# A change to a kernel

A Trainium2 kernel in raw Bass for eight cores. Each change is traced through the code before it is run; then its result is given, and at the end why.

## The inputs

From the reference program:

~~~python
kernel_name = 'mk_seq_preln_d1_jaxref_4096_1a0668'
def setup_inputs(seed: int = 0):
    np.random.seed(seed)
    _w = jnp.asarray
    def _L0_attn_setup():
        import jax, jax.numpy as jnp
        import numpy as np
        H = 4096
        D = H // 4
        key = jax.random.key(seed)
        k1, k2, k3, k4, k5 = jax.random.split(key, 5)
        x = jax.random.normal(k1, (4, 4096, H), dtype=jnp.float32)
        s_in = 1.0 / np.sqrt(H)
        Wqkv = jax.random.normal(k2, (H, 3 * D), dtype=jnp.float32) * s_in
        bqkv = jax.random.normal(k3, (3 * D,), dtype=jnp.float32) * 0.01
        Wo = jax.random.normal(k4, (D, H), dtype=jnp.float32) * (1.0 / np.sqrt(D))
        bo = jax.random.normal(k5, (H,), dtype=jnp.float32) * 0.01
        return {'x': x, 'Wqkv': Wqkv, 'bqkv': bqkv, 'Wo': Wo, 'bo': bo}
    _L0_attn_in = _L0_attn_setup()
    def _L0_ffn_setup():
        import jax, jax.numpy as jnp
        import numpy as np
        GROUP = 128
        def dequant(q, scales, zeros):
            out_dim, in_dim = q.shape
            g = in_dim // GROUP
            w = (q.astype(jnp.float32).reshape(out_dim, g, GROUP) - zeros[:, :, None]) * scales[:, :, None]
            return w.reshape(out_dim, in_dim)
        key = jax.random.key(seed)
        ks = jax.random.split(key, 10)
        H, I = (4096, 11008)
        B, S = (64, 1)
        inp = {'x': jax.random.normal(ks[0], (B, S, H), dtype=jnp.float32), 'gate_qweight': jax.random.randint(ks[1], (I, H), 0, 16, dtype=jnp.int32), 'gate_scales': jax.random.uniform(ks[2], (I, H // GROUP), dtype=jnp.float32) * 0.02, 'gate_zeros': jax.random.uniform(ks[3], (I, H // GROUP), dtype=jnp.float32) * 16.0, 'up_qweight': jax.random.randint(ks[4], (I, H), 0, 16, dtype=jnp.int32), 'up_scales': jax.random.uniform(ks[5], (I, H // GROUP), dtype=jnp.float32) * 0.02, 'up_zeros': jax.random.uniform(ks[6], (I, H // GROUP), dtype=jnp.float32) * 16.0, 'down_qweight': jax.random.randint(ks[7], (H, I), 0, 16, dtype=jnp.int32), 'down_scales': jax.random.uniform(ks[8], (H, I // GROUP), dtype=jnp.float32) * 0.02, 'down_zeros': jax.random.uniform(ks[9], (H, I // GROUP), dtype=jnp.float32) * 16.0}
        return inp
    _L0_ffn_in = _L0_ffn_setup()
    _d = {
        "L0_attn_x": _L0_attn_in["x"],
        "L0_attn_Wqkv": _L0_attn_in["Wqkv"],
        "L0_attn_bqkv": _L0_attn_in["bqkv"],
        "L0_attn_Wo": _L0_attn_in["Wo"],
        "L0_attn_bo": _L0_attn_in["bo"],
        "L0_ffn_gate_qweight": _L0_ffn_in["gate_qweight"],
        "L0_ffn_gate_scales": _L0_ffn_in["gate_scales"],
        "L0_ffn_gate_zeros": _L0_ffn_in["gate_zeros"],
        "L0_ffn_up_qweight": _L0_ffn_in["up_qweight"],
        "L0_ffn_up_scales": _L0_ffn_in["up_scales"],
        "L0_ffn_up_zeros": _L0_ffn_in["up_zeros"],
        "L0_ffn_down_qweight": _L0_ffn_in["down_qweight"],
        "L0_ffn_down_scales": _L0_ffn_in["down_scales"],
        "L0_ffn_down_zeros": _L0_ffn_in["down_zeros"],
    }
    _x0 = _d["L0_attn_x"]
    _d["L0_attn_x"] = jax.random.normal(jax.random.fold_in(jax.random.key(seed), 1), (4, 2048, 4096), dtype=_x0.dtype)
    del _x0
    return _d
~~~

## The kernel

This version passes the check below. Parts that the changes do not touch are left out, as marked.

~~~python
import contextlib
import numpy as np
import ml_dtypes
import concourse.bass as bass
import concourse.mybir as mybir
from concourse.bass_utils import run_bass_kernel_spmd
F32 = mybir.dt.float32
BF16 = mybir.dt.bfloat16
U16 = mybir.dt.uint16
AF = mybir.ActivationFunctionType
ALU = mybir.AluOpType
AX = mybir.AxisListType
H = 4096
S = 2048
TOK = 1024
D = 1024
FI = 11008
NHC = H // 128
NDC = D // 128
NIC = FI // 128
EPS = 1e-5
QSCALE = 1.0 / 32.0
IKINDS = ((0, 64, 0, 2), (64, 16, 64, 8), (80, 4, 80, 32), (84, 2, 84, 64))
NM = NIC
NPR = NM // 2
U_A11, U_A12, U_A22, U_S1, U_S3, U_S2, U_S4 = range(7)
# ... lines 27 to 39 stand in the diff
    if (_jo, KCH[_ci][2]) not in DSZ:
        DSZ.append((_jo, KCH[_ci][2]))
DSZ_LAST = [max(x for x, (jo, ci) in enumerate(DST) if (jo, KCH[ci][2]) == s) for s in DSZ]
# ... lines 43 to 47 left out
def build_nc():
# ... lines 49 to 63 left out
    d_y = dram("y", [128, NHC, TOK], F32, "ExternalOutput")
    d_ha = dram("ha_scr", [128, NIC, TOK], BF16, "Internal")
    with contextlib.ExitStack() as ctx:
        def sem(name):
            return ctx.enter_context(nc.semaphore(name))
        def sems(name, n):
            return [sem(f"{name}{i}") for i in range(n)]
# ... lines 71 to 79 left out
        s_bo = const("bo_sb", 32, F32, 4)
# ... lines 81 to 86 left out
        s_grp = const("grp_sb", 128, BF16, 2)
        s_msk = const("msk_sb", 2, F32, 4)
        org = 18048
        def at(name, kib, cols, dt):
            return nc.alloc_sbuf_tensor_at(name, [128, cols], dt, offset=org + int(kib * 1024))
        s_x = [at("x0", 16, 32 * 512, BF16), at("x1", 148, 32 * 512, BF16),
               at("x2", 64, 32 * 512, BF16), at("x3", 96, 32 * 512, BF16)]
# ... lines 94 to 104 left out
        s_o = [at(f"o{i}", 180 + 2 * i, D, BF16) for i in range(2)]
        s_wo = at("wo_bf", 64, NHC * NDC * 128, BF16)
        s_xo = [at(f"xo{i}", 16 + 2 * i, 512, F32) for i in range(4)]
# ... lines 108 to 125 stand in the diff
        s_sz = [at(f"sz{i}", 176 + 2 * i, 512, F32) for i in range(2)]
        s_bf = at("b_f", 180, 256, F32)
        s_bh = at("b_h", 181, 256, BF16)
        s_bw = [at(f"b_w{i}", 181.5 + 0.5 * i, 256, BF16) for i in range(2)]
        s_xg1, s_xg2, s_xgd = (at(n, 182.5 + i, 512, BF16) for i, n in enumerate(("xg1", "xg2", "xgd")))
# ... lines 131 to 133 left out
        s_sg11, s_sg12, s_sg21, s_sg22 = (at(f"sg{i}", 193.5 + 2 * i, 512, F32) for i in range(4))
        s_hao = at("hao", 201.5, 2 * TOK, BF16)
        s_ha = at("ha", 0, NIC * TOK, BF16)
# ... lines 137 to 141 left out
        bk = [ctx.enter_context(nc.psum_tensor(f"bank{i}", [128, 512], F32)) for i in range(8)]
        ld_id, ld_grp, ld_bias, v_cst, a_bq = sem("ld_id"), sem("ld_grp"), sem("ld_bias"), sem("v_cst"), sem("a_bq")
        ld_x = [sems(f"ld_x{c}_", 4) for c in range(4)]
        ld_w, t_vu = sems("ld_w", 3), sem("t_vu")
        v_sq, t_s, a_ln, v_ln, v_nm, v_xn = (sem("v_sq"), sem("t_s"), sem("a_ln"), sem("v_ln"),
                                             sem("v_nm"), sem("v_xn"))
        t_qk, a_qk, t_v, a_v = sem("t_qk"), sem("a_qk"), sem("t_v"), sem("a_v")
        t_sc, v_mx, v_nmx, a_x, v_rs, v_ri = (sem("t_sc"), sem("v_mx"), sem("v_nmx"), sem("a_x"),
                                              sem("v_rs"), sem("v_ri"))
# ... lines 151 to 158 stand in the diff
        ld_ha, ld_dsz, ld_dst = sems("ld_ha", 11), sems("ld_dsz", 6), sems("ld_dst", 3)
# ... lines 160 to 170 stand in the diff
        def prog_sync(e):
            e.dma_start(out=s_id[:], in_=d_id).then_inc(ld_id, 16)
            e.dma_start(out=s_grp[:], in_=d_grp).then_inc(ld_grp, 16)
            e.dma_start(out=s_msk[:], in_=d_msk).then_inc(ld_grp, 16)
            def load_weights(m):
                if m >= 2:
                    e.wait_ge(v_b, 3 * (m - 2) + 1)
# ... lines 178 to 184 stand in the diff
                if n >= 4:
# ... lines 186 to 213 stand in the diff
                z = DSZ.index((jo, kind))
                if x == min(y for y, (j2, c2) in enumerate(DST) if j2 == jo and KCH[c2][2] == kind):
# ... lines 216 to 219 left out
                if x == 1:
                    e.wait_ge(t_p, T_ALL)
# ... lines 222 to 225 left out
        def prog_vector(e):
# ... lines 227 to 291 left out
            def deq(m, tile, half, out):
                e.scalar_tensor_tensor(
                    out=out[:].rearrange("p (k o) -> p k o", k=16),
                    in0=s_stg[tile][:, half * 2048:(half + 1) * 2048].rearrange("p (k o) -> p k o", k=16),
                    scalar=8.0,
                    in1=s_sz[m % 2][:, tile * 128:(tile + 1) * 128].unsqueeze(1).to_broadcast([128, 16, 128]),
                    op0=ALU.subtract, op1=ALU.mult).then_inc(v_w, 1)
            def slot_free(m, u):
                if last_reader(m, u) > 0:
                    e.wait_ge(t_p, last_reader(m, u))
            def make_a11(m):
# ... lines 303 to 334 stand in the diff
                    e.wait_ge(v_b, 3 * m)
                e.scalar_tensor_tensor(out=s_bf[:], in0=s_sz[m % 2][:, 256:512], scalar=8.0,
                                       in1=s_sz[m % 2][:, 0:256], op0=ALU.subtract, op1=ALU.mult).then_inc(v_b, 1)
                e.wait_ge(v_b, 3 * m + 1)
# ... lines 339 to 357 stand in the diff
                e.scalar_tensor_tensor(out=s_t2[t][:], in0=s2[:], scalar=1.0 / H, in1=s_t2[t][:],
                                       op0=ALU.mult, op1=ALU.subtract).then_inc(v_l2, 1)
                e.wait_ge(a_l2, 2 * t + 2)
                e.reciprocal(out=s_rs2[t][:], in_=s_t2[t][:]).then_inc(v_l2, 1)
                e.wait_ge(v_l2, 3 * t + 2)
                e.scalar_tensor_tensor(out=s_mr2[t][:], in0=s1[:], scalar=1.0 / H, in1=s_rs2[t][:],
                                       op0=ALU.mult, op1=ALU.mult).then_inc(v_l2, 1)
                e.wait_ge(v_l2, 3 * t + 3)
            e.wait_ge(v_ot, 8)
            for n in range(2 * NHC):
# ... lines 368 to 377 stand in the diff
                    make_a11(0)
                if n == 8:
                    make_a12(0)
                if n == 10:
                    make_a21(0)
# ... lines 383 to 457 stand in the diff
                if pr >= 1 and a == 1:
# ... lines 459 to 471 stand in the diff
                if m + 1 < NM:
                    make_a11(m + 1)
                    make_a12(m + 1)
                    make_a21(m + 1)
# ... lines 476 to 482 stand in the diff
                    make_s3(m + 1)
# ... lines 484 to 490 stand in the diff
                if m % 2 == 1:
                    e.wait_ge(t_p, pos("a5", m))
                    gated(m // 2, 1, bk[3], s_sg12, 3)
            def down_sub(x):
                jo, ci = DST[x]
                b, n, kind = KCH[ci]
# ... lines 497 to 501 left out
                e.tensor_tensor(
                    out=s_dtm[x % 2][:, 0:n * 128].rearrange("p (k o) -> p k o", k=n),
                    in0=s_dst[x % 3][:, 0:n * 128].rearrange("p (k o) -> p k o", k=n),
                    in1=s_dsz[z % 6][:, 128:256].unsqueeze(1).to_broadcast([128, n, 128]),
                    op=ALU.subtract).then_inc(v_ds, 1)
            def down_mul(x):
                jo, ci = DST[x]
# ... lines 509 to 524 left out
        def prog_scalar(e):
# ... lines 526 to 575 left out
            def exps(qt):
# ... lines 577 to 579 left out
                for kc in range(4):
                    e.activation(out=s_p[qt % 2][:, kc * 512:(kc + 1) * 512], in_=bk[kc][:], func=AF.Exp,
                                 bias=s_nm[:, qt:qt + 1], scale=1.0,
                                 accum_out=s_sum[:, 4 * qt + kc: 4 * qt + kc + 1]).then_inc(a_x, 1)
            exps(0)
            for qt in range(8):
# ... lines 586 to 588 left out
                e.activation(out=s_pt[qt % 2][:, 0:1024], in_=bk[4][:].bitcast(BF16), func=AF.Identity,
                             bias=0.0, scale=1.0).then_inc(a_t, 1)
# ... lines 591 to 595 left out
                for dh in range(2):
                    e.wait_ge(t_pv, 2 * qt + dh + 1)
                    e.activation(out=s_o[qt % 2][:, dh * 512:(dh + 1) * 512], in_=bk[6 + dh][:],
                                 func=AF.Identity, bias=0.0, scale=s_ri[:, qt:qt + 1]).then_inc(a_o, 1)
            def ln2_root(t):
                e.wait_ge(t_st, 2 * NHC * (t + 1))
                e.wait_ge(t_d, NHC * (t + 1))
                e.activation(out=s_t2[t][:], in_=bk[4 + t][:], func=AF.Square, bias=0.0,
                             scale=1.0 / H).then_inc(a_l2, 1)
                e.wait_ge(v_l2, 3 * t + 1)
                e.activation(out=s_t2[t][:], in_=s_t2[t][:], func=AF.Sqrt, bias=s_eps[:, 0:1],
                             scale=1.0).then_inc(a_l2, 1)
            for n in range(2 * NHC):
# ... lines 609 to 640 stand in the diff
            def silu(pr, sg, gate, a):
# ... lines 642 to 663 stand in the diff
            for jo in range(NHC):
                e.wait_ge(t_dc, DST.index((jo, 11)) + 1)
                for t in range(2):
# ... lines 667 to 669 left out
                    e.activation(out=s_acc[n % 2][:], in_=dbank(jo, t)[:], func=AF.Identity, bias=0.0,
                                 scale=1.0).then_inc(a_y, 1)
        def prog_tensor(e):
# ... lines 673 to 685 left out
            def qk_group(w, t):
# ... lines 687 to 693 left out
                for j in range(NHC):
                    if w in (0, 24):
                        e.wait_ge(v_xn, c * NHC + j + 1)
                    last = e.matmul(out=bk[(w % 2) * 2 + t][:], lhsT=s_w[w % 3][:, j * 128:(j + 1) * 128],
# ... lines 698 to 818 left out
            for n in range(2 * NHC):
# ... lines 820 to 824 left out
                for dc in range(NDC):
                    last = e.matmul(out=bk[n % 4][:],
# ... lines 827 to 829 left out
                last.then_inc(t_d, 1)
                if n >= 2:
# ... lines 832 to 845 stand in the diff
                                    rhs=b[:, j * 512:(j + 1) * 512], start=(start and j == 0), stop=(j == 15),
                                    skip_group_check=not start)
                return last
# ... lines 849 to 916 stand in the diff
                a4(m)
                if m + 1 < NM:
                    a0(m + 1)
                a5(m)
                c6(m)
            for x, (jo, ci) in enumerate(DST):
# ... lines 923 to 936 stand in the diff
            e.dma_start(out=s_bo[:], in_=d_bo).then_inc(ld_bias, 16)
            def load_x(c, i):
# ... lines 939 to 977 left out
            for jg in range(8):
                e.dma_start(out=s_wo[:, jg * 4096:(jg + 1) * 4096], in_=d_wo[jg]).then_inc(ld_wo[jg], 16)
# ... lines 980 to 986 stand in the diff
                            in_=s_hao[:].rearrange("p (k t) -> p k t", k=2)).then_inc(st_ha, 16)
            def load_ha(i):
                n = min(8, NIC - 8 * i)
                e.dma_start(out=s_ha[:, 8 * i * TOK:(8 * i + n) * TOK].rearrange("p (k t) -> p k t", k=n),
                            in_=d_ha[:, 8 * i:8 * i + n, :]).then_inc(ld_ha[i], 16)
# ... lines 992 to 1008 stand in the diff
                            accum_op=ALU.add).then_inc(st_y[n % 2], 16)
            for i in range(2):
# ... lines 1011 to 1108 left out
~~~

## The check

Each version is built for the chip and then run in the instruction-level simulator with its race detector on. The run must end, and the outputs must be finite and agree with the reference within bounds. A version can fail by a data race, a semaphore race, a deadlock, NaN or inf, wrong values, a read of memory that it has not written, or a refusal by the build. The simulator fills memory that was never written with NaN and refuses most reads of bytes that still belong to an earlier tile. The race detector takes semaphore waits and drains, with what follows from them, as order. Queue order serves between TensorE's matmuls and transposes, except in the row-tile case below; on another engine it does not order a compute instruction's write after an earlier compute instruction's read, whatever the distance. It also counts as data races, when nothing orders them, two engines on one PSUM bank and 32-partition quadrant, reads included; two matmuls from different row tiles of one tiling mode into one bank and quadrant; and two Pool instructions in which different Q7 cores both read or both write the same 16 partitions, the cores being counted from each operand's start partition. A wait on an engine's compute instruction covers its earlier compute instructions. Most reads of SBUF or PSUM bytes last written under another tensor's name are refused, padding included.

## Change 1, to the kernel above

~~~diff
--- before.py
+++ after.py
@@ -27,13 +27,16 @@
 NSLOT = 11
 def pos(k, m):
     if m == 0:
-        return {"a0": 1, "b1": 2, "c3": 3, "a2": 4, "a4": 5, "a5": 7, "c6": 8}[k]
+        return {"c11": 2, "c21": 3, "c12": 6, "c22": 7}[k]
+    if m == 1:
+        return {"a0": 1, "b1": 4, "a2": 5, "c3": 8, "a4": 9, "a5": 11, "c6": 12}[k]
     if k == "a0":
-        return 7 * m - 1
-    n = 7 * m + {"c3": 2, "a2": 3, "b1": 4, "a4": 5, "a5": 7, "c6": 8}[k]
+        return 7 * m - 4
+    n = 7 * m + {"c3": -1, "a2": 0, "b1": 1, "a4": 2, "a5": 4, "c6": 5}[k]
     return n - 1 if m == NM - 1 and k in ("a5", "c6") else n
+NORD = (7, 6, 5, 4, 3, 2, 1, 0)
 READER = {U_A11: "a0", U_A12: "b1", U_A22: "c6", U_S1: "a4", U_S3: "c3", U_S2: "a2", U_S4: "a5"}
-KCH = [(b, 8, 0) for b in range(0, 64, 8)] + [(64, 8, 1), (72, 8, 1), (80, 4, 2), (84, 2, 3)]
+KCH = [(8 * i, 8, 0) for i in (0, 1, 6, 3, 4, 2, 5, 7)] + [(64, 8, 1), (72, 8, 1), (80, 4, 2), (84, 2, 3)]
 DST = [(jo, ci) for ci in range(12) for jo in range(4)] + [(jo, ci) for jo in range(4, NHC) for ci in range(12)]
 DSZ = []
 for _jo, _ci in DST:
@@ -108,18 +111,17 @@
         s_r1c = [at(f"r1c{i}", 24 + 2 * i, 512, F32) for i in range(4)]
         s_r1b = [at(f"r1b{i}", 201.5 + i, 512, BF16) for i in range(4)]
         s_r1q = [at(f"r1q{i}", 189.5 + i, 512, BF16) for i in range(4)]
-        s_rr = [at(f"rr{i}", 193.5 + 2 * i, 512, F32) for i in range(4)]
-        s_t2 = [at("l2t0", 32, 512, F32), at("l2t1", 96, 512, F32)]
-        s_rs2 = [at("l2r0", 34, 512, F32), at("l2r1", 98, 512, F32)]
-        s_mr2 = [at("l2m0", 36, 512, F32), at("l2m1", 100, 512, F32)]
+        s_rr = [at(f"rr{i}", 193.5 + 4 * i, 1024, F32) for i in range(2)]
+        s_r1h = at("r1h", 64, NHC * 512, F32)
+        s_t2 = [at("l2t0", 32, 512, F32), at("l2t1", 189.5, 512, F32)]
+        s_rs2 = [at("l2r0", 34, 512, F32), at("l2r1", 191.5, 512, F32)]
+        s_mr2 = [at("l2m0", 36, 512, F32), at("l2m1", 193.5, 512, F32)]
         s_xh1 = at("xg_hi1", 201.5, 512, BF16)
         s_xf1 = at("xg_f1", 202.5, 512, F32)
         s_xh2 = at("xg_hi2", 204.5, 512, BF16)
-        s_xfd = at("xg_fd", 193.5, 512, F32)
-        s_xhd = at("xg_hid", 195.5, 512, BF16)
-        s_b11, s_t3, s_b12, s_b21, s_t1, s_b22, s_t4 = (at(n, 16 * i, 16 * 512, BF16) for i, n in enumerate(
-            ("b11", "t3", "b12", "b21", "t1", "b22", "t4")))
-        s_tt2 = at("t2", 32, 16 * 512, BF16)
+        s_b11, s_t3, s_b22, s_b21, s_t1, s_t4, s_b12 = (at(n, 16 * i, 16 * 512, BF16) for i, n in enumerate(
+            ("b11", "t3", "b22", "b21", "t1", "t4", "b12")))
+        s_tt2 = at("t2", 96, 16 * 512, BF16)
         s_wsl = [at(f"wsl{i}", 112 + 4 * i, 2048, BF16) for i in range(NSLOT)]
         s_a21 = at("a21", 156, 2048, BF16)
         s_stg = [at("stg0", 160, 4096, U16), at("stg1", 168, 4096, U16)]
@@ -151,8 +153,9 @@
         t_t, a_t, v_t, t_pv, a_o, t_ot, v_ot = (sem("t_t"), sem("a_t"), sem("v_t"), sem("t_pv"),
                                                 sem("a_o"), sem("t_ot"), sem("v_ot"))
         ld_wo, ld_xo, t_d, v_r1, st_r1 = sems("ld_wo", 8), sems("ld_xo", 4), sem("t_d"), sem("v_r1"), sems("st_r1", 4)
+        st_h, t_n2 = sems("st_h", 8), sem("t_n2")
         a_rb, t_st, a_l2, v_l2 = sem("a_rb"), sem("t_st"), sem("a_l2"), sem("v_l2")
-        ld_rr, v_m2, v_n2 = sems("ld_rr", 4), sem("v_m2"), sem("v_n2")
+        ld_rr, v_m2, v_n2 = sems("ld_rr", 2), sem("v_m2"), sem("v_n2")
         ld_stg, ld_sz, v_w, v_b, t_p = sems("ld_stg", 2), sems("ld_sz", 2), sem("v_w"), sem("v_b"), sem("t_p")
         a_s, v_c, a_g, v_h, st_ha = sem("a_s"), sem("v_c"), sem("a_g"), sem("v_h"), sem("st_ha")
         v_t2, t_xg, a_xg, v_xg = sem("v_t2"), sem("t_xg"), sem("a_xg"), sem("v_xg")
@@ -160,11 +163,15 @@
         v_ds, v_dd, t_dc, a_y = sem("v_ds"), sem("v_dd"), sem("t_dc"), sem("a_y")
         st_y = sems("st_y", 2)
         def wslot(m, u):
-            return s_wsl[(7 * m + u + 4) % NSLOT]
+            return s_wsl[((u if m == 0 else 7 * m - 3 + u) + 4) % NSLOT]
         def last_reader(m, u):
+            if m == 2 and u < 4:
+                return pos("c22", 0)
             if u >= 4:
-                return pos(READER[u - 4], m - 1) if m >= 1 else 0
-            return pos(READER[u + 3], m - 2) if m >= 2 else 0
+                return pos(READER[u - 4], m - 1) if m >= 2 else 0
+            return pos(READER[u + 3], m - 2) if m >= 3 else 0
+        def w_done(m, k):
+            return k if m == 0 else 8 * m - 4 + k
         T_ALL = pos("c6", NM - 1)
         def dbank(jo, t):
             return bk[((6, 7), (0, 1), (2, 4), (3, 5))[jo % 4][t]]
@@ -178,7 +185,7 @@
                 e.dma_start(out=s_sz[m % 2][:], in_=d_gusz[m // 2, m % 2]).then_inc(ld_sz[m % 2], 16)
                 for i in range(2):
                     if m >= 1:
-                        e.wait_ge(v_w, 8 * (m - 1) + (2 if i == 0 else 4))
+                        e.wait_ge(v_w, w_done(m - 1, 2 if i == 0 else 4))
                     e.dma_start(out=s_stg[i][:], in_=d_gu[2 * (m // 2) + i, m % 2]).then_inc(ld_stg[i], 16)
             def load_xo(n):
                 t, j = n // NHC, n % NHC
@@ -186,28 +193,28 @@
                     e.wait_ge(v_r1, n - 3)
                 e.dma_start(out=s_xo[n % 4][:],
                             in_=d_x[t, j // 8, :, (j % 8) * 512:(j % 8 + 1) * 512]).then_inc(ld_xo[n % 4], 16)
-            def load_rr(m):
-                t, j = m // NHC, m % NHC
-                e.wait_ge(st_r1[m % 4], 16 * (m // 4 + 1))
-                if m >= 4:
-                    e.wait_ge(v_n2, m - 3)
-                e.dma_start(out=s_rr[m % 4][:],
-                            in_=d_y[:, j, t * 512:(t + 1) * 512]).then_inc(ld_rr[m % 4], 16)
+            def load_rr(k):
+                for m in (2 * k, 2 * k + 1):
+                    e.wait_ge(st_r1[m % 4], 16 * (m // 4 + 1))
+                if k >= 2:
+                    e.wait_ge(v_n2, k - 1)
+                e.dma_start(out=s_rr[k % 2][:].rearrange("p (k t) -> p k t", k=2),
+                            in_=d_y[:, 2 * k:2 * k + 2, 0:512]).then_inc(ld_rr[k % 2], 16)
             e.wait_ge(t_pv, 16)
             for n in range(4):
                 load_xo(n)
             load_weights(0)
             for n in range(4, 2 * NHC):
                 load_xo(n)
-                if n == 24:
+                if n == 15:
                     load_weights(1)
-                if n >= 36:
-                    load_rr(n - 36)
-            for m in range(28, 2 * NHC):
-                load_rr(m)
+                if n >= 37 and n % 2 == 1:
+                    load_rr((n - 37) // 2)
+            load_rr(14)
+            load_rr(15)
             for m in range(2, NM):
                 load_weights(m)
-            e.wait_ge(v_w, 8 * (NM - 1) + 4)
+            e.wait_ge(v_w, w_done(NM - 1, 4))
             e.wait_ge(v_b, 3 * NM)
             for x, (jo, ci) in enumerate(DST):
                 b, n, kind = KCH[ci]
@@ -303,32 +310,32 @@
                 e.wait_ge(ld_sz[m % 2], 16 * (m // 2 + 1))
                 e.wait_ge(ld_stg[0], 16 * (m + 1))
                 slot_free(m, U_A11)
-                if m >= 1:
-                    e.wait_ge(v_w, 8 * m)
+                if m >= 2:
+                    e.wait_ge(v_w, w_done(m - 1, 8))
                 deq(m, 0, 0, wslot(m, U_A11))
             def make_a12(m):
                 slot_free(m, U_A12)
                 deq(m, 0, 1, wslot(m, U_A12))
             def make_a21(m):
                 e.wait_ge(ld_stg[1], 16 * (m + 1))
-                deq(m, 1, 0, s_a21)
+                deq(m, 1, 0, s_a21 if m else wslot(0, 2))
             def make_a22(m):
                 slot_free(m, U_A22)
-                deq(m, 1, 1, wslot(m, U_A22))
+                deq(m, 1, 1, wslot(m, U_A22) if m else wslot(0, 3))
             def make_s1(m):
                 slot_free(m, U_S1)
-                e.wait_ge(v_w, 8 * m + 4)
+                e.wait_ge(v_w, w_done(m, 4))
                 e.tensor_add(out=wslot(m, U_S1)[:], in0=s_a21[:], in1=wslot(m, U_A22)[:]).then_inc(v_w, 1)
             def make_s3(m):
                 slot_free(m, U_S3)
                 e.tensor_sub(out=wslot(m, U_S3)[:], in0=wslot(m, U_A11)[:], in1=s_a21[:]).then_inc(v_w, 1)
             def make_s2(m):
                 slot_free(m, U_S2)
-                e.wait_ge(v_w, 8 * m + 5)
+                e.wait_ge(v_w, w_done(m, 5))
                 e.tensor_sub(out=wslot(m, U_S2)[:], in0=wslot(m, U_S1)[:], in1=wslot(m, U_A11)[:]).then_inc(v_w, 1)
             def make_s4(m):
                 slot_free(m, U_S4)
-                e.wait_ge(v_w, 8 * m + 7)
+                e.wait_ge(v_w, w_done(m, 7))
                 e.tensor_sub(out=wslot(m, U_S4)[:], in0=wslot(m, U_A12)[:], in1=wslot(m, U_S2)[:]).then_inc(v_w, 1)
             def make_b(m):
                 if m >= 1:
@@ -339,19 +346,35 @@
                 e.tensor_copy(out=s_bh[:], in_=s_bf[:]).then_inc(v_b, 1)
                 e.wait_ge(v_b, 3 * m + 2)
                 if m >= 2:
-                    e.wait_ge(t_p, pos("c6", m - 2))
+                    e.wait_ge(t_p, pos("c6" if m >= 3 else "c22", m - 2))
                 e.scalar_tensor_tensor(out=s_bw[m % 2][:], in0=s_bh[:], scalar=s_msk[:, 0:1], in1=s_bf[:],
                                        op0=ALU.mult, op1=ALU.add).then_inc(v_b, 1)
-            def norm_mul(m):
-                e.wait_ge(ld_rr[m % 4], 16 * (m // 4 + 1))
-                rr = s_rr[m % 4][:]
-                e.tensor_mul(out=rr, in0=rr, in1=s_rs2[m // NHC][:]).then_inc(v_m2, 1)
-            def norm_sub(m):
-                t, j = m // NHC, m % NHC
-                e.wait_ge(v_m2, m + 1)
-                xn = ((s_b11, s_b21), (s_b12, s_b22))[t][j // 16]
-                e.tensor_sub(out=xn[:, (j % 16) * 512:(j % 16 + 1) * 512], in0=s_rr[m % 4][:],
-                             in1=s_mr2[t][:]).then_inc(v_n2, 1)
+            def norm_mul(k):
+                e.wait_ge(ld_rr[k % 2], 16 * (k // 2 + 1))
+                rr = s_rr[k % 2][:].rearrange("p (k t) -> p k t", k=2)
+                e.tensor_tensor(out=rr, in0=rr, in1=s_rs2[0][:].unsqueeze(1).to_broadcast([128, 2, 512]),
+                                op=ALU.mult).then_inc(v_m2, 1)
+            def norm_sub(k):
+                e.wait_ge(v_m2, k + 1)
+                xn = (s_b11, s_b21)[k // 8][:, (k % 8) * 1024:(k % 8 + 1) * 1024]
+                e.tensor_tensor(out=xn.rearrange("p (k t) -> p k t", k=2),
+                                in0=s_rr[k % 2][:].rearrange("p (k t) -> p k t", k=2),
+                                in1=s_mr2[0][:].unsqueeze(1).to_broadcast([128, 2, 512]),
+                                op=ALU.subtract).then_inc(v_n2, 1)
+            def norm4_mul(i):
+                c = NORD[i]
+                e.wait_ge(st_h[c], 64)
+                rr = s_r1h[:, c * 2048:(c + 1) * 2048].rearrange("p (k t) -> p k t", k=4)
+                e.tensor_tensor(out=rr, in0=rr, in1=s_rs2[1][:].unsqueeze(1).to_broadcast([128, 4, 512]),
+                                op=ALU.mult).then_inc(v_m2, 1)
+            def norm4_sub(i):
+                c = NORD[i]
+                e.wait_ge(v_m2, 16 + i + 1)
+                xn = (s_b12, s_b22)[c // 4][:, (c % 4) * 2048:(c % 4 + 1) * 2048]
+                e.tensor_tensor(out=xn.rearrange("p (k t) -> p k t", k=4),
+                                in0=s_r1h[:, c * 2048:(c + 1) * 2048].rearrange("p (k t) -> p k t", k=4),
+                                in1=s_mr2[1][:].unsqueeze(1).to_broadcast([128, 4, 512]),
+                                op=ALU.subtract).then_inc(v_n2, 1)
             def ln2_stats(t):
                 s1, s2 = bk[4 + t], bk[6 + t]
                 e.wait_ge(a_l2, 2 * t + 1)
@@ -368,10 +391,11 @@
                 j = n % NHC
                 e.wait_ge(t_d, n + 1)
                 e.wait_ge(ld_xo[n % 4], 16 * (n // 4 + 1))
-                if n >= 4:
+                if 4 <= n < NHC:
                     e.wait_ge(st_r1[n % 4], 16 * (n // 4))
                     e.wait_ge(a_rb, 2 * (n - 4) + 2)
-                e.scalar_tensor_tensor(out=s_r1c[n % 4][:], in0=bk[n % 4][:], scalar=s_bo[:, j:j + 1],
+                r1 = s_r1c[n % 4][:] if n < NHC else s_r1h[:, j * 512:(j + 1) * 512]
+                e.scalar_tensor_tensor(out=r1, in0=bk[n % 4][:], scalar=s_bo[:, j:j + 1],
                                        in1=s_xo[n % 4][:], op0=ALU.add, op1=ALU.add).then_inc(v_r1, 1)
                 if n == 6:
                     e.wait_ge(ld_grp, 32)
@@ -383,75 +407,85 @@
                 if n == 12:
                     make_a22(0)
                 if n == 14:
-                    make_s1(0)
-                if n == 16:
-                    make_s3(0)
-                if n == 18:
-                    make_s2(0)
+                    make_b(0)
+                if n == 17:
+                    make_a11(1)
                 if n == 20:
-                    make_s4(0)
-                if n == 22:
-                    make_b(0)
+                    make_a12(1)
+                if n == 23:
+                    make_a21(1)
+                if n == 26:
+                    make_a22(1)
+                if n == 29:
+                    make_b(1)
                 if n == 35:
                     ln2_stats(0)
-                if n >= 36:
-                    norm_mul(n - 36)
-                    if n >= 37:
-                        norm_sub(n - 37)
-            for m in range(28, NHC):
-                norm_mul(m)
-                norm_sub(m - 1)
-            norm_sub(NHC - 1)
+                if n >= 37 and n % 2 == 1:
+                    norm_mul((n - 37) // 2)
+                if n >= 38 and n % 2 == 0:
+                    norm_sub((n - 38) // 2)
+            norm_sub(13)
+            for k in (14, 15):
+                norm_mul(k)
+                norm_sub(k)
+            e.wait_ge(v_n2, 16)
             ln2_stats(1)
-            e.wait_ge(v_n2, NHC)
-            for m in range(NHC, 2 * NHC):
-                norm_mul(m)
-                if m > NHC:
-                    norm_sub(m - 1)
-                if m == NHC + 12:
-                    e.wait_ge(a_xg, 2)
-                    e.scalar_tensor_tensor(out=s_xg1[:], in0=s_xh1[:], scalar=s_msk[:, 1:2], in1=bk[6][:],
-                                           op0=ALU.mult, op1=ALU.add).then_inc(v_xg, 1)
-            norm_sub(2 * NHC - 1)
+            e.wait_ge(a_rb, 4 * NHC)
             for i in range(4):
-                e.wait_ge(st_r1[i], 16 * 16)
-            e.wait_ge(a_rb, 4 * NHC)
-            e.wait_ge(v_n2, 2 * NHC)
-            for i in range(2):
-                w = slice(i * 4096, (i + 1) * 4096)
-                e.tensor_sub(out=s_t3[:, w], in0=s_b22[:, w], in1=s_b12[:, w]).then_inc(v_t2, 1)
-            for i in range(2):
-                w = slice(i * 4096, (i + 1) * 4096)
-                e.tensor_sub(out=s_t1[:, w], in0=s_b12[:, w], in1=s_b11[:, w]).then_inc(v_t2, 1)
+                norm4_mul(i)
+                if i >= 1:
+                    norm4_sub(i - 1)
+            norm4_sub(3)
+            e.wait_ge(v_n2, 20)
+            make_s1(1)
+            make_s3(1)
+            make_s2(1)
+            make_s4(1)
+            e.wait_ge(a_xg, 2)
+            e.scalar_tensor_tensor(out=s_xg1[:], in0=s_xh1[:], scalar=s_msk[:, 1:2], in1=bk[4][:],
+                                   op0=ALU.mult, op1=ALU.add).then_inc(v_xg, 1)
+            for i in range(4):
+                e.wait_ge(st_r1[i], 16 * 8)
+            def sub4(out, in0, in1, c):
+                w = slice(c * 2048, (c + 1) * 2048)
+                e.tensor_sub(out=out[:, w], in0=in0[:, w], in1=in1[:, w]).then_inc(v_t2, 1)
+            for i in range(4, 8):
+                norm4_mul(i)
+                norm4_sub(i)
+                e.wait_ge(v_n2, 16 + i + 1)
+                if i == 7:
+                    for c in (3, 2, 1, 0):
+                        sub4(s_t1, s_b12, s_b11, c)
+                sub4(s_t3, s_b22, s_b12, NORD[i])
+            e.wait_ge(v_t2, 8)
+            for c in (3, 2, 1, 0):
+                e.wait_ge(t_n2, 8 - c)
+                sub4(s_tt2, s_b22, s_t1, c)
             e.wait_ge(a_xg, 3)
-            e.scalar_tensor_tensor(out=s_xg2[:], in0=s_xh2[:], scalar=s_msk[:, 1:2], in1=bk[7][:],
+            e.scalar_tensor_tensor(out=s_xg2[:], in0=s_xh2[:], scalar=s_msk[:, 1:2], in1=bk[2][:],
                                    op0=ALU.mult, op1=ALU.add).then_inc(v_xg, 1)
-            e.tensor_tensor(out=s_xfd[:], in0=s_xf1[:], in1=bk[7][:], op=ALU.subtract).then_inc(v_xg, 1)
-            e.wait_ge(v_t2, 4)
-            for i in range(2):
-                w = slice(i * 4096, (i + 1) * 4096)
-                e.tensor_sub(out=s_tt2[:, w], in0=s_b22[:, w], in1=s_t1[:, w]).then_inc(v_t2, 1)
+            e.wait_ge(v_xg, 1)
+            e.tensor_tensor(out=s_xf1[:], in0=s_xf1[:], in1=bk[2][:], op=ALU.subtract).then_inc(v_xg, 1)
+            e.wait_ge(v_t2, 12)
             e.wait_ge(v_xg, 3)
-            e.tensor_copy(out=s_xhd[:], in_=s_xfd[:]).then_inc(v_xg, 1)
-            e.wait_ge(v_t2, 6)
-            for i in range(2):
-                w = slice(i * 4096, (i + 1) * 4096)
-                e.tensor_sub(out=s_t4[:, w], in0=s_b21[:, w], in1=s_tt2[:, w]).then_inc(v_t2, 1)
+            e.tensor_copy(out=s_xh1[:], in_=s_xf1[:]).then_inc(v_xg, 1)
+            for c in (3, 2, 1, 0):
+                sub4(s_t4, s_b21, s_tt2, c)
             e.wait_ge(v_xg, 4)
-            e.scalar_tensor_tensor(out=s_xgd[:], in0=s_xhd[:], scalar=s_msk[:, 1:2], in1=s_xfd[:],
+            e.scalar_tensor_tensor(out=s_xgd[:], in0=s_xh1[:], scalar=s_msk[:, 1:2], in1=s_xf1[:],
                                    op0=ALU.mult, op1=ALU.add).then_inc(v_xg, 1)
             def add_c11(m):
                 e.wait_ge(t_p, pos("b1", m))
-                e.wait_ge(a_s, 3 * m + 1)
+                e.wait_ge(a_s, 3 * m - 2)
                 e.tensor_tensor(out=s_s1[m % 2][:], in0=bk[3 * (m % 2) + 1][:], in1=s_s1[m % 2][:],
                                 op=ALU.add).then_inc(v_c, 1)
             def add_c22(m):
                 e.wait_ge(t_p, pos("c3", m))
-                e.wait_ge(a_s, 3 * m + 3)
+                e.wait_ge(a_s, 3 * m)
                 e.tensor_tensor(out=s_s4[:], in0=bk[3 * (m % 2) + 2][:], in1=s_s4[:], op=ALU.add).then_inc(v_c, 1)
             def add_c21(m):
                 e.wait_ge(t_p, pos("c6", m))
-                e.wait_ge(a_s, 3 * m + 2)
+                e.wait_ge(a_s, 3 * m - 1)
                 e.tensor_tensor(out=s_s2[:], in0=bk[3 * (m % 2) + 2][:], in1=s_s2[:], op=ALU.add).then_inc(v_c, 1)
             def gated(pr, i, up, sg, a):
                 e.wait_ge(a_g, 4 * pr + a)
@@ -459,13 +493,13 @@
                     e.wait_ge(st_ha, 16 * pr)
                 e.tensor_tensor(out=s_hao[:, i * 512:(i + 1) * 512], in0=up[:], in1=sg[:],
                                 op=ALU.mult).then_inc(v_h, 1)
-            for m in range(NM + 1):
-                if 1 <= m < NM:
+            for m in range(1, NM + 1):
+                if 2 <= m < NM:
                     make_s4(m)
-                if m >= 1:
+                if m >= 2:
                     add_c21(m - 1)
                     if m % 2 == 0:
-                        e.wait_ge(v_c, 3 * m)
+                        e.wait_ge(v_c, 3 * (m - 1))
                         gated((m - 1) // 2, 2, s_s2, s_sg21, 4)
                 if m == NM:
                     break
@@ -476,7 +510,7 @@
                     make_a22(m + 1)
                 add_c11(m)
                 if m % 2 == 1:
-                    e.wait_ge(v_c, 3 * m + 1)
+                    e.wait_ge(v_c, 3 * m - 2)
                     gated(m // 2, 0, s_s1[1], s_sg11, 1)
                 if m + 1 < NM:
                     make_s1(m + 1)
@@ -484,7 +518,7 @@
                     make_s2(m + 1)
                 add_c22(m)
                 if m % 2 == 1:
-                    e.wait_ge(v_c, 3 * m + 2)
+                    e.wait_ge(v_c, 3 * m - 1)
                     gated(m // 2, 3, s_s4, s_sg22, 2)
                 if m + 1 < NM:
                     make_b(m + 1)
@@ -609,32 +643,33 @@
                 e.wait_ge(v_r1, n + 1)
                 if n >= 4:
                     e.wait_ge(t_st, 2 * (n - 4) + 2)
-                e.activation(out=s_r1b[n % 4][:], in_=s_r1c[n % 4][:], func=AF.Identity, bias=0.0,
+                r1 = s_r1c[n % 4][:] if n < NHC else s_r1h[:, (n - NHC) * 512:(n - NHC + 1) * 512]
+                e.activation(out=s_r1b[n % 4][:], in_=r1, func=AF.Identity, bias=0.0,
                              scale=1.0).then_inc(a_rb, 1)
-                e.activation(out=s_r1q[n % 4][:], in_=s_r1c[n % 4][:], func=AF.Square, bias=0.0,
+                e.activation(out=s_r1q[n % 4][:], in_=r1, func=AF.Square, bias=0.0,
                              scale=1.0).then_inc(a_rb, 1)
                 if n == 34:
                     ln2_root(0)
             ln2_root(1)
             e.wait_ge(t_xg, 1)
-            e.activation(out=s_xh1[:], in_=bk[6][:], func=AF.Identity, bias=0.0, scale=1.0).then_inc(a_xg, 1)
-            e.activation(out=s_xf1[:], in_=bk[6][:], func=AF.Identity, bias=0.0, scale=1.0).then_inc(a_xg, 1)
+            e.activation(out=s_xh1[:], in_=bk[4][:], func=AF.Identity, bias=0.0, scale=1.0).then_inc(a_xg, 1)
+            e.activation(out=s_xf1[:], in_=bk[4][:], func=AF.Identity, bias=0.0, scale=1.0).then_inc(a_xg, 1)
             def hold_s1(m):
                 pr = m // 2
                 e.wait_ge(t_p, pos("a0", m))
-                if m >= 2:
+                if m >= 3:
                     e.wait_ge(a_g if m % 2 == 0 else v_h, 4 * (pr - 1) + 1)
                 e.activation(out=s_s1[m % 2][:], in_=bk[3 * (m % 2)][:], func=AF.Identity, bias=0.0,
                              scale=1.0).then_inc(a_s, 1)
             def hold_s2(m):
                 e.wait_ge(t_p, pos("a2", m))
-                if m >= 1:
+                if m >= 2:
                     e.wait_ge(a_g if m % 2 == 1 else v_h, 4 * ((m - 1) // 2) + 4)
                 e.activation(out=s_s2[:], in_=bk[3 * (m % 2)][:], func=AF.Identity, bias=0.0,
                              scale=1.0).then_inc(a_s, 1)
             def hold_s4(m):
                 e.wait_ge(t_p, pos("a4", m))
-                if m >= 1:
+                if m >= 2:
                     e.wait_ge(a_g if m % 2 == 1 else v_h, 4 * ((m - 1) // 2) + 2)
                 e.activation(out=s_s4[:], in_=bk[3 * (m % 2)][:], func=AF.Identity, bias=0.0,
                              scale=1.0).then_inc(a_s, 1)
@@ -642,22 +677,30 @@
                 if pr >= 1:
                     e.wait_ge(v_h, 4 * (pr - 1) + a)
                 e.activation(out=sg[:], in_=gate[:], func=AF.Silu, bias=0.0, scale=1.0).then_inc(a_g, 1)
-            hold_s1(0)
+            hold_s1(1)
             e.wait_ge(t_xg, 2)
-            e.activation(out=s_xh2[:], in_=bk[7][:], func=AF.Identity, bias=0.0, scale=1.0).then_inc(a_xg, 1)
-            for m in range(NM):
+            e.activation(out=s_xh2[:], in_=bk[2][:], func=AF.Identity, bias=0.0, scale=1.0).then_inc(a_xg, 1)
+            hold_s2(1)
+            e.wait_ge(t_p, pos("c22", 0))
+            silu(0, s_sg11, bk[0], 1)
+            silu(0, s_sg22, bk[7], 2)
+            silu(0, s_sg12, bk[6], 3)
+            silu(0, s_sg21, bk[1], 4)
+            hold_s4(1)
+            hold_s1(2)
+            for m in range(2, NM):
                 if m % 2 == 1:
-                    e.wait_ge(v_c, 3 * m)
+                    e.wait_ge(v_c, 3 * (m - 1))
                     silu(m // 2, s_sg21, s_s2, 4)
                 hold_s2(m)
                 hold_s4(m)
                 if m % 2 == 0:
-                    e.wait_ge(v_c, 3 * m + 1)
+                    e.wait_ge(v_c, 3 * m - 2)
                     silu(m // 2, s_sg11, s_s1[0], 1)
                 if m + 1 < NM:
                     hold_s1(m + 1)
                 if m % 2 == 0:
-                    e.wait_ge(v_c, 3 * m + 2)
+                    e.wait_ge(v_c, 3 * m - 1)
                     silu(m // 2, s_sg22, s_s4, 2)
                     e.wait_ge(t_p, pos("a5", m))
                     silu(m // 2, s_sg12, bk[0], 3)
@@ -832,14 +875,6 @@
                     ln2_sums(n - 2)
             ln2_sums(2 * NHC - 2)
             ln2_sums(2 * NHC - 1)
-            def group_sums(t, b1, b2, bank):
-                for j in range(NHC):
-                    if t == 1:
-                        e.wait_ge(v_n2, NHC + j + 1)
-                    x = (b1, b2)[j // 16]
-                    last = e.matmul(out=bank[:], lhsT=s_grp[:], rhs=x[:, (j % 16) * 512:(j % 16 + 1) * 512],
-                                    start=(j == 0), stop=(j == NHC - 1))
-                last.then_inc(t_xg, 1)
             def product(bank, m, u, b, start):
                 for j in range(16):
                     last = e.matmul(out=bank[:], lhsT=wslot(m, u)[:, j * 128:(j + 1) * 128],
@@ -849,68 +884,107 @@
             def zeros(bank, m, tile, xg):
                 return e.matmul(out=bank[:], lhsT=s_bw[m % 2][:, tile * 128:(tile + 1) * 128], rhs=xg[:],
                                 start=False, stop=True, skip_group_check=True)
-            def read_by(m, a):
-                e.wait_ge(a_g if m % 2 == 0 else v_h, 4 * (m // 2 - 1) + a)
             def a0(m):
-                e.wait_ge(v_w, 8 * m + 1)
+                e.wait_ge(v_w, w_done(m, 1))
                 if m >= 2:
-                    read_by(m, 3)
+                    e.wait_ge(a_g if m % 2 == 0 else v_h, 4 * (m // 2 - 1) + 3)
                 product(bk[3 * (m % 2)], m, U_A11, s_b11, True).then_inc(t_p, 1)
             def b1(m):
-                e.wait_ge(v_w, 8 * m + 2)
+                e.wait_ge(v_w, w_done(m, 2))
                 e.wait_ge(v_b, 3 * m + 3)
-                if m >= 2:
-                    e.wait_ge(v_c, 3 * (m - 2) + 1)
+                if m == 2:
+                    e.wait_ge(a_g, 4)
+                elif m >= 3:
+                    e.wait_ge(v_c, 3 * (m - 2) - 2)
                 product(bk[3 * (m % 2) + 1], m, U_A12, s_b21, True)
-                if m == 0:
-                    e.wait_ge(v_xg, 1)
                 zeros(bk[3 * (m % 2) + 1], m, 0, s_xg1).then_inc(t_p, 1)
             def c3(m):
-                e.wait_ge(v_w, 8 * m + 6)
+                e.wait_ge(v_w, w_done(m, 6))
                 e.wait_ge(v_b, 3 * m + 3)
-                if m >= 2:
-                    e.wait_ge(v_c, 3 * (m - 2) + 3)
+                if m == 2:
+                    e.wait_ge(v_xg, 3)
+                else:
+                    e.wait_ge(v_c, 3 * (m - 2))
                 product(bk[3 * (m % 2) + 2], m, U_S3, s_t3, True)
-                if m == 0:
-                    e.wait_ge(v_xg, 2)
                 zeros(bk[3 * (m % 2) + 2], m, 1, s_xg2).then_inc(t_p, 1)
             def a2(m):
-                e.wait_ge(v_w, 8 * m + 7)
-                e.wait_ge(a_s, 3 * m + 1)
+                e.wait_ge(v_w, w_done(m, 7))
+                e.wait_ge(a_s, 3 * m - 2)
                 product(bk[3 * (m % 2)], m, U_S2, s_tt2, False).then_inc(t_p, 1)
             def a4(m):
-                e.wait_ge(a_s, 3 * m + 2)
+                e.wait_ge(a_s, 3 * m - 1)
                 product(bk[3 * (m % 2)], m, U_S1, s_t1, False).then_inc(t_p, 1)
             def a5(m):
-                e.wait_ge(v_w, 8 * m + 8)
-                e.wait_ge(a_s, 3 * m + 3)
+                e.wait_ge(v_w, w_done(m, 8))
+                e.wait_ge(a_s, 3 * m)
                 product(bk[3 * (m % 2)], m, U_S4, s_b22, False)
                 zeros(bk[3 * (m % 2)], m, 0, s_xg2).then_inc(t_p, 1)
             def c6(m):
-                e.wait_ge(v_c, 3 * m + 2)
+                e.wait_ge(v_c, 3 * m - 1)
                 product(bk[3 * (m % 2) + 2], m, U_A22, s_t4, False)
-                if m == 0:
+                if m == 1:
                     e.wait_ge(v_xg, 5)
                 zeros(bk[3 * (m % 2) + 2], m, 1, s_xgd).then_inc(t_p, 1)
-            e.wait_ge(v_n2, NHC)
+            def plain(bank, tile, x1, x2, blocks, first, last):
+                for j in blocks:
+                    w = wslot(0, 2 * tile + j // 16)
+                    x = (x1, x2)[j // 16]
+                    e.matmul(out=bank[:], lhsT=w[:, (j % 16) * 128:(j % 16 + 1) * 128],
+                             rhs=x[:, (j % 16) * 512:(j % 16 + 1) * 512], start=(j == first), stop=False)
+            def group_sum(bank, x1, x2, blocks, first, last):
+                for j in blocks:
+                    x = (x1, x2)[j // 16]
+                    mm = e.matmul(out=bank[:], lhsT=s_grp[:], rhs=x[:, (j % 16) * 512:(j % 16 + 1) * 512],
+                                  start=(j == first), stop=(j == last))
+                return mm
+            e.wait_ge(v_n2, 16)
             e.wait_ge(v_l2, 3)
             e.wait_ge(ld_grp, 32)
-            group_sums(0, s_b11, s_b21, bk[6])
+            group_sum(bk[4], s_b11, s_b21, range(NHC), 0, NHC - 1).then_inc(t_xg, 1)
+            e.wait_ge(v_w, 4)
             e.wait_ge(v_r1, 2 * NHC)
-            a0(0)
+            plain(bk[0], 0, s_b11, s_b21, range(NHC), 0, None)
+            plain(bk[1], 1, s_b11, s_b21, range(NHC), 0, None)
+            a0(1)
+            e.wait_ge(v_xg, 1)
+            e.wait_ge(v_b, 3)
+            e.matmul(out=bk[0][:], lhsT=s_bw[0][:, 0:128], rhs=s_xg1[:], start=False, stop=True).then_inc(t_p, 1)
+            e.matmul(out=bk[1][:], lhsT=s_bw[0][:, 128:256], rhs=s_xg1[:], start=False, stop=True).then_inc(t_p, 1)
+            b1(1)
             e.wait_ge(v_l2, 6)
-            group_sums(1, s_b12, s_b22, bk[7])
-            b1(0)
-            e.wait_ge(v_t2, 2)
-            c3(0)
-            e.wait_ge(v_t2, 6)
-            a2(0)
-            a4(0)
-            a0(1)
-            a5(0)
-            e.wait_ge(v_t2, 8)
-            c6(0)
-            for m in range(1, NM):
+            for i in range(8):
+                e.wait_ge(v_n2, 16 + i + 1)
+                blocks = range(4 * NORD[i], 4 * NORD[i] + 4)
+                plain(bk[6], 0, s_b12, s_b22, blocks, 4 * NORD[0], None)
+                plain(bk[7], 1, s_b12, s_b22, blocks, 4 * NORD[0], None)
+                mm = group_sum(bk[2], s_b12, s_b22, blocks, 4 * NORD[0], 4 * NORD[7] + 3)
+                mm.then_inc(t_n2 if i < 7 else t_xg, 1)
+            e.wait_ge(v_w, w_done(1, 8))
+            for i in range(4):
+                e.wait_ge(v_t2, (1, 2, 3, 8)[i])
+                c = 3 - i
+                for j in range(4 * c, 4 * c + 4):
+                    e.matmul(out=bk[5][:], lhsT=wslot(1, U_S3)[:, j * 128:(j + 1) * 128],
+                             rhs=s_t3[:, j * 512:(j + 1) * 512], start=(j == 12), stop=False)
+            e.wait_ge(a_s, 1)
+            for i in range(4):
+                e.wait_ge(v_t2, 9 + i)
+                c = 3 - i
+                for j in range(4 * c, 4 * c + 4):
+                    last = e.matmul(out=bk[3][:], lhsT=wslot(1, U_S2)[:, j * 128:(j + 1) * 128],
+                                    rhs=s_tt2[:, j * 512:(j + 1) * 512], start=False, stop=(j == 3),
+                                    skip_group_check=True)
+            last.then_inc(t_p, 1)
+            e.wait_ge(v_xg, 2)
+            e.matmul(out=bk[6][:], lhsT=s_bw[0][:, 0:128], rhs=s_xg2[:], start=False, stop=True).then_inc(t_p, 1)
+            e.matmul(out=bk[7][:], lhsT=s_bw[0][:, 128:256], rhs=s_xg2[:], start=False, stop=True).then_inc(t_p, 1)
+            e.matmul(out=bk[5][:], lhsT=s_bw[1][:, 128:256], rhs=s_xg2[:], start=False, stop=True).then_inc(t_p, 1)
+            a4(1)
+            a0(2)
+            a5(1)
+            e.wait_ge(v_t2, 16)
+            c6(1)
+            for m in range(2, NM):
                 c3(m)
                 a2(m)
                 b1(m)
@@ -923,14 +997,14 @@
                 b, n, kind = KCH[ci]
                 e.wait_ge(v_dd, x + 1)
                 if jo == 0:
-                    e.wait_ge(ld_ha[ci if ci < 11 else 10], 16)
+                    e.wait_ge(ld_ha[b // 8], 16)
                 if jo >= 4 and ci == 0:
                     e.wait_ge(a_y, 2 * (jo - 4) + 2)
                 for t in range(2):
                     for kk in range(n):
                         last = e.matmul(out=dbank(jo, t)[:], lhsT=s_dwt[x % 4][:, kk * 128:(kk + 1) * 128],
                                         rhs=s_ha[:, (b + kk) * TOK + t * 512:(b + kk) * TOK + (t + 1) * 512],
-                                        start=(b + kk == 0), stop=(b + kk == NIC - 1))
+                                        start=(ci == 0 and kk == 0), stop=(b + kk == NIC - 1))
                 last.then_inc(t_dc, 1)
         def prog_gpsimd(e):
             e.dma_start(out=s_bqkv[:], in_=d_bqkv).then_inc(ld_bias, 16)
@@ -980,7 +1054,11 @@
             for n in range(2 * NHC):
                 t, j = n // NHC, n % NHC
                 e.wait_ge(v_r1, n + 1)
-                e.dma_start(out=d_y[:, j, t * 512:(t + 1) * 512], in_=s_r1c[n % 4][:]).then_inc(st_r1[n % 4], 16)
+                if t == 0:
+                    e.dma_start(out=d_y[:, j, 0:512], in_=s_r1c[n % 4][:]).then_inc(st_r1[n % 4], 16)
+                else:
+                    e.dma_start(out=d_y[:, j, 512:1024],
+                                in_=s_r1h[:, j * 512:(j + 1) * 512]).then_inc(st_h[j // 4], 16)
             def store_ha(pr):
                 e.wait_ge(v_h, 4 * pr + 4)
                 e.dma_start(out=d_ha[:, 2 * pr:2 * pr + 2, :],
@@ -992,17 +1070,19 @@
             for pr in range(NPR - 1):
                 store_ha(pr)
             e.wait_ge(st_ha, 16 * (NPR - 1))
-            for i, k in enumerate(("a0", "c3", "a2", "b1")):
+            for i, k in ((0, "a0"), (1, "c3"), (6, "a2"), (3, "b1")):
                 e.wait_ge(t_p, pos(k, NM - 1))
                 load_ha(i)
             store_ha(NPR - 1)
-            for i in range(4, 11):
-                e.wait_ge(t_dc, 4 * (i - 4) + 1)
+            for n, i in enumerate((4, 2, 5, 7, 8, 9, 10)):
+                e.wait_ge(t_dc, 4 * n + 1)
                 if i == 10:
                     e.wait_ge(st_ha, 16 * NPR)
                 load_ha(i)
             for i in range(4):
-                e.wait_ge(st_r1[i], 16 * 16)
+                e.wait_ge(st_r1[i], 16 * 8)
+            for c in range(8):
+                e.wait_ge(st_h[c], 64)
             for n in range(2 * NHC):
                 e.wait_ge(a_y, n + 1)
                 e.dma_start(out=d_y[:, n // 2, (n % 2) * 512:(n % 2 + 1) * 512], in_=s_acc[n % 2][:],
~~~

### Trace

1. The hunks in order.
- `pos`, `NORD`, `KCH`: m=0 becomes plain products (c11, c21, c12, c22), m≥1 is renumbered, and the down blocks are permuted.
- SBUF: `s_rr` becomes two 4 KiB tiles; `s_r1h` is new at 64 to 128; `s_t2[1]`, `s_rs2[1]`, `s_mr2[1]` move to 189.5, 191.5, 193.5; `s_b22`, `s_t4`, `s_b12` move; `s_tt2` moves to 96, on top of `s_b12`.
- Semaphores: `st_h` (8) and `t_n2` are new; `ld_rr` has 2.
- `wslot`, `last_reader`, `w_done`: seven slots per m from m=1, four for m=0.
- Sync: stage waits go through `w_done`; `load_weights(1)` is at n=15; `load_rr` takes pairs.
- Vector: `make_*`, `norm4_*`, chunked `sub4`, xg from bk[4] and bk[2], counts shifted by one m.
- Scalar: reads `s_r1h`, bk[4], bk[2]; pair 0's silus read bk 0, 7, 6, 1.
- Tensor: `group_sum`, `plain`, chunked c3(1) and a2(1).
- Down: `ld_ha[b // 8]` and a start flag by ci.
- Gpsimd: stores of `s_r1h`, `load_ha` order, closing waits.

2. Does `pos` match the order of `t_p` increments? Tensor issues a0(1)=1, c11=2, c21=3, b1(1)=4, chunked a2(1)=5, c12=6, c22=7, c3(1)=8, a4(1)=9, a0(2)=10, a5(1)=11, c6(1)=12. The table gives those numbers, and `7 * m - 4` gives 10 at m=2. For m=2, c3=13, a2=14, b1=15, a4=16, a0(3)=17, a5=18, c6=19, as the formula says. It agrees.

3. Are the slots free when written? m=0 takes 4 to 7. m=1 takes 8, 9, 10, 0, 1, 2, 3. m=2 takes 4 to 10. So m=2, u<4 replaces m=0's weights, and `return pos("c22", 0)` covers them. m=2, u=4 to 6 replaces m=1's u=0 to 2, whose readers are `READER[u - 4]`. m=3, u<4 takes slots 0 to 3, m=1's u=3 to 6, read by `READER[u + 3]`. The table is consistent.

4. `w_done(1, k)` is 4+k. m=0 makes four increments (n=8 to 12); A11(1) to A22(1) make 5 to 8. `load_weights(1)` waits for v_w 2 and 4, reached at Vector n=10 and n=12, whose xo loads are issued by then. No cycle starts here.

5. `s_r1h` lies over `s_wo` (64 KiB at 64). Block j of both is 2 KiB at 64+2j, if `s_wo` is read block by block; its lhsT index is left out. The r1h write at n=32+j follows `e.wait_ge(t_d, n + 1)`, after the second pass has used block j. Scalar and the store DMA read r1h. Before it is rewritten, `e.wait_ge(a_rb, 4 * NHC)` and `e.wait_ge(st_h[c], 64)` (four stores of 16 per chunk) cover both.

6. r1h chunks 6 and 7 share 112 to 128 with slots 0 to 3, which S1(1) to S4(1) fill. `e.wait_ge(v_n2, 20)` stands first and covers norm4 of chunks 7, 6, 5, 4. That also frees 96 to 112 for `s_b12`, written at i=4 to 7. `s_t1` at 64 to 80 is written after v_n2 24, when chunks 0 and 1 are used up.

7. `s_t2[1]` and `s_rs2[1]` lie over `s_r1q`. Scalar writes the first after `t_st` reaches 128, and Vector writes the second after waiting for `a_l2`. `s_mr2[1]` lies over rr[0], whose last reader is norm_sub(14); `e.wait_ge(v_n2, 16)` precedes `ln2_stats(1)`. The addresses of `s_s1`, `s_s2`, `s_s4` are left out, so their overlap with 189.5 to 193.5 cannot be checked.

8. The paired norm: n=37, 39, ..., 63 gives norm_mul 0 to 13; n=38 to 62 gives norm_sub 0 to 12; then 13, 14, 15. `load_rr(2)` at n=41 needs v_n2 1, from Vector n=38, whose xo is already issued. v_n2 ends at 16. It runs.

9. Banks: `group_sum` into bk[4] follows `v_l2` 3, the last read of bank 4's sums. `plain` into bk[0] and bk[1] follows all 64 `v_r1`. bk[6], bk[7] and bk[5] follow `v_l2` 6. `b1(1)` overwrites bk[4] after `v_xg` 1, which itself follows `a_xg` 2. The Trainium skill's PSUM page says two engines on one bank and quadrant collide, and here waits keep them apart.

10. Now `s_tt2` over `s_b12`: is each b12 chunk read before tt2 replaces it? Vector does
`for c in (3, 2, 1, 0):`
`e.wait_ge(t_n2, 8 - c)`
`sub4(s_tt2, s_b22, s_t1, c)`.
The required values are 5, 6, 7 and 8.
Tensor increments in `for i in range(8):` by `mm.then_inc(t_n2 if i < 7 else t_xg, 1)`.
- i=0, chunk 7: t_n2 = 1.
- i=3, chunk 4: t_n2 = 4.
- i=4, b12 chunk 3: t_n2 = 5, which passes c=3.
- i=6, b12 chunk 1: t_n2 = 7, which passes c=1.
- i=7, b12 chunk 0: the increment goes to `t_xg` (now 2), and t_n2 stays 7.
The wait for c=0 asks for 8.

11. Could another instruction supply the eighth? `t_n2` is created in this diff, so unchanged lines cannot name it for this purpose, and the diff's only increment is that one. One matmul carries one `then_inc`, either to `t_n2` or to `t_xg`. `group_sum` itself increments nothing, and bank 4's call goes to `t_xg`. So t_n2 ends at 7 and Vector stops at c=0.

12. What hangs on it? v_t2 stands at 8 + 3 = 11. Tensor's chunked a2(1) has `e.wait_ge(v_t2, 9 + i)`, which at i=3 asks for 12 and never gets it. Scalar passes `t_xg` 2 and writes `s_xh2`, then stops in `hold_s2(1)` on t_p 5. Sync stops in `load_weights(3)` on `v_w` for m=2, and gpsimd on `v_h`. No queue can proceed.

13. Could a race be met earlier? The `sub4(s_t3, ...)` writes over `s_xo` and `s_r1c` follow `e.wait_ge(st_r1[i], 16 * 8)` and a_rb 128. The tt2 writes over b12 also follow `e.wait_ge(v_t2, 8)`, which covers Vector's own b12 reads. `s_xh1` and `s_xf1` over `s_r1b` follow t_st 128. No earlier unordered pair shows in the printed lines.

14. Later parts, briefly: `KCH` keeps first block ci=0 at b=0, and `ld_ha[b // 8]` matches the gpsimd order 0, 1, 6, 3, 4, 2, 5, 7. They are never reached.

15. Weighing: the wait `t_n2 >= 8` against seven increments holds on every schedule, since no timing can make up a missing increment. Hidden address overlaps are only possible faults. The forecast is that the run stops with Vector waiting for ever on `t_n2` and Tensor on `v_t2`, a deadlock.

Verdict before the run: it deadlocks (chance of passing: 3 in 100).

### Result

The version deadlocked.

~~~text
DeadlockException: Deadlock detected!
simulate(): machine quiescent with 5 timeline(s) still parked — deadlock:
  Core 0: DVE is stuck at I-3155 (EventSemaphore, just before kernel.py:451): t_n2 (Sem174) is 7 and must be >= 8. Everything found on this core that adds to it has run; PE I-16708 (Matmult, kernel.py:937) is the last in program order.
  Core 0: ACT is stuck at I-10180 (EventSemaphore, just before kernel.py:668): t_p (Sem189) is 4 and must be >= 5. PE I-16763 (Matmult, kernel.py:974) would add 1, but comes 4 instructions after I-16759, where PE is stuck; 594 more instructions would add to it.
  Core 0: PE is stuck at I-16759 (EventSemaphore, just before kernel.py:974): v_t2 (Sem195) is 11 and must be >= 12. DVE I-3156 (TensorTensor, kernel.py:451) would add 1, but comes 1 instruction after I-3155, where DVE is stuck; 4 more instructions would add to it.
  Core 0: SP is stuck at I-377 (EventSemaphore, just before kernel.py:189): v_w (Sem187) is 12 and must be >= 14. DVE I-3174 (TensorScalarPtr, kernel.py:300) would add 1, but comes 19 instructions after I-3155, where DVE is stuck; 671 more instructions would add to it.
  Core 0: PL is stuck at I-33906 (EventSemaphore, just before kernel.py:1064): v_h (Sem193) is 0 and must be >= 4. DVE I-3186 (TensorTensor, kernel.py:494) would add 1, but comes 31 instructions after I-3155, where DVE is stuck; 171 more instructions would add to it.
~~~

## Trying a fix

Steps 10 and 11 found it: DVE's `t_n2` is 7 and must be 8, because the i=7 increment goes to `t_xg`. PE's `v_t2` 11 of 12 follows. The c=0 pass needs a wait on `t_xg` 2, which covers the last reads of `s_b12`.

~~~diff
--- before.py
+++ after.py
@@ -460,5 +460,5 @@
             e.wait_ge(v_t2, 8)
             for c in (3, 2, 1, 0):
-                e.wait_ge(t_n2, 8 - c)
+                e.wait_ge(t_n2 if c else t_xg, 8 - c if c else 2)
                 sub4(s_tt2, s_b22, s_t1, c)
             e.wait_ge(a_xg, 3)
~~~

`t_xg` reaches 2 at the last matmul of `group_sum` for chunk 0, after both `plain` calls on it, and that matmul needs nothing from the `s_tt2` passes. Thus `v_t2` reaches 12 and `t_p` 5. The printed counts of `v_xg`, `a_s`, `a_g` and `v_c` then close for m=1 and m=2. The remaining risk is a race or an address overlap in left-out lines that the deadlock hid; passing is likely. Chance of passing: 85 in 100.

The patched version passed the check.

The run confirms that the wait on `t_xg` 2 ends the deadlock and that no race or address overlap, the risk named in the forecast, stops the check; the patched version was not run on a chip. The patch cures the fault. It orders no more than needed: the passes c = 3, 2 and 1 keep their own waits on `t_n2`, so the chunked overlap stays. No other printed place has the slip.

## Why change 1 failed

The deciding rule is arithmetic in the code: a wait for at least a count passes only if increments of that same semaphore reach it, on any schedule.

Before the change `s_tt2` also lay over `s_b12`, both at 32. There `e.wait_ge(a_xg, 3)` stood before the writes, and that increment followed `t_xg` 2. The change moved it behind the chunked loop.

The Trainium skill's page on debugging hangs lists unsatisfiable semaphore waits as a cause, so a chip would hang too (not run).

The trace in hindsight. The forecast of a deadlock was right. Step 10 decided it by counting `t_n2` to 7 against a wait for 8; steps 11 and 12 hold as well.

Step 4 is false in two places. It says "m=0 makes four increments (n=8 to 12)" and that v_w 2 and 4 are "reached at Vector n=10 and n=12". `make_a11(0)` stands under `if n == 6`, so the increments fall at n = 6, 8, 10 and 12, and v_w 2 is reached at n=8. Its conclusion holds.

Steps 5 and 7 left open what rests on left-out lines, the `s_wo` index and the `s_s1` addresses. The pass of the patched version speaks for both under the checker.

To carry over. When a loop's last trip sends its increment to a different semaphore, count the increments each semaphore really receives and compare that total with the largest value any wait asks of it.
